# A change to a kernel

A Trainium2 kernel in raw Bass. Each change is traced through the code before it is run; then its result is given, and at the end why.

## The inputs

The reference program's inputs, by name, type and shape:

~~~text
x: float32 [4, 256, 256]
fside_BxS2xS2_0: float32 [4, 256, 256]
ctx_1024: float32 [4, 256, 128]
L0_attn_Wq: float32 [256, 256]
L0_attn_Wk: float32 [256, 256]
L0_attn_Wv: float32 [256, 256]
L0_attn_Wo: float32 [256, 256]
L0_ffn_w_gate: float32 [256, 1024]
L0_ffn_w_up: float32 [256, 1024]
L0_ffn_w_down: float32 [1024, 256]
L1_attn_norm_w: float32 [256]
L1_attn_W_skip: float32 [512, 256]
L1_attn_W_in: float32 [512, 256]
L1_attn_conv_w: float32 [512, 1, 4]
L1_attn_conv_b: float32 [512]
L1_attn_W_d1: float32 [128, 512]
L1_attn_W_d2: float32 [512, 128]
L1_attn_b_d2: float32 [512]
L1_attn_W_Bm: float32 [16, 512]
L1_attn_W_Cm: float32 [16, 512]
L1_attn_A_log: float32 [512, 16]
L1_attn_W_D: float32 [512]
L1_attn_W_out: float32 [256, 512]
L1_xattn_Wq: float32 [128, 128]
L1_xattn_bq: float32 [128]
L1_xattn_Wk: float32 [128, 128]
L1_xattn_bk: float32 [128]
L1_ffn_router_weight: float32 [32, 256]
L1_ffn_w_gate: float32 [32, 256, 96]
L1_ffn_w_up: float32 [32, 256, 96]
L1_ffn_w_down: float32 [32, 96, 256]
L1_ffn_sw_gate: float32 [256, 512]
L1_ffn_sw_up: float32 [256, 512]
L1_ffn_sw_down: float32 [512, 256]
L1_ffn_sgate_w: float32 [256, 1]
~~~

## The kernel

This version passes the check below. Parts that the changes do not touch are left out, as marked.

~~~python
from contextlib import ExitStack, contextmanager
import numpy as np
import concourse.bass as bass
from concourse import mybir
F32 = mybir.dt.float32
BF16 = mybir.dt.bfloat16
F32R = mybir.dt.float32r
ALU = mybir.AluOpType
ACT = mybir.ActivationFunctionType
AX = mybir.AxisListType
P = 128
B, S, D = 4, 256, 256
TT = S // P
KD = D // P
T = B * S
# ... lines 16 to 19 left out
EI, NS, R, KC = 512, 16, 128, 4
KE = EI // P
NX, FX, FSH = 32, 96, 512
NCH = (NX * FX + FSH) // P
SCH = FSH // P
HALF = T // 2
EPS_LN = 1e-5
EPS_Q = 1e-6
QMAX = 127.0
MAGIC = 12582912.0
ROUNDS = 6
TB = 64
NBLK = S // TB
NQ = 4
@contextmanager
def fresh_addresses(nc):
    nc.disable_value_cache = True
    yield
    nc.disable_value_cache = False
class Count:
    def __init__(self, sem, per, lanes=1):
        self.sem, self.steps, self.per = sem, per, per * lanes
    def credit(self, eng, passes=1):
        eng.sem_inc(self.sem, passes * self.per)
    def now(self, eng, i, k, lane=0):
        eng.wait_ge(self.sem, (i + 1) * self.per + lane * self.steps + k + 1)
    def before(self, eng, i, k, lane=0):
        eng.wait_ge(self.sem, i * self.per + lane * self.steps + k + 1)
    def of(self, eng, b, k):
        eng.wait_ge(self.sem, b * self.per + k + 1)
def counts(sems, lanes=1, **per):
    return [Count(sems.new(name), n, lanes) for name, n in per.items()]
def buffers(ctx, nc):
    def sb(name, shape, dt=F32):
        return ctx.enter_context(nc.sbuf_tensor(name, shape, dt))
    def ps(name, banks=1):
        return ctx.enter_context(nc.psum_tensor(name, [P, 512 * banks], F32))
    return sb, ps
class Semaphores:
    def __init__(self, nc):
        self.nc, self.used, self.stale, self.cleared = nc, [], [], []
    def new(self, name):
        self.used.append(self.nc.alloc_semaphore(name))
        return self.used[-1]
    def clear_stale(self, eng):
        for sem in self.stale:
            eng.sem_clear(sem)
        self.cleared, self.stale = self.stale, []
    def next_phase(self):
        for sem in self.cleared:
            self.nc.release_semaphore(sem)
        self.cleared, self.stale, self.used = [], self.stale + self.used, []
class Norm:
    def __init__(self, ctx, nc):
        sb, _ = buffers(ctx, nc)
        self.nc, self.sems = nc, Semaphores(nc)
        self.X = sb("X", [P, B, TT, D])
        self.XN = sb("XN", [P, B, TT, D])
        self.xnT = sb("xnT", [P, KD, T])
        self.stats = sb("ln_stats", [P, B * TT, 6])
        self.mv = sb("ln_mean_var", [P, B * TT, 2])
        self.ve = sb("ln_var_eps", [P, B * TT])
        self.rstd = sb("ln_rstd", [P, B * TT])
        self.mhalf = sb("minus_half", [P, B * TT])
# ... lines 84 to 89 stand in the diff
        sem = lambda n: nc.alloc_semaphore(n)
        self.x_loaded = [sem(f"x{b}_loaded") for b in range(B)]
        self.consts = sem("consts")
        self.stats_ready = sem("ln_stats_ready")
        self.mv_ready = sem("ln_mv_ready")
# ... lines 95 to 100 stand in the diff
        with fresh_addresses(self.nc):
            for h in range(TT):
                eng.bn_stats(self.stats[:, b * TT + h, :], self.X[:, b, h, :]).then_inc(self.stats_ready, 1)
    def aggregate(self, eng, r, b):
        n = B * TT
        for t in range(TT * b, TT * (b + 1)):
            eng.wait_ge(self.stats_ready, r * n + t + 1)
            eng.bn_aggr(self.mv[:, t, :], self.stats[:, t, :]).then_inc(self.mv_ready, 1)
    def scaled(self, eng, r, b):
        eng.wait_ge(self.rstd_ready, r * B + b + 1)
        for t in range(TT * b, TT * (b + 1)):
            eng.tensor_scalar(self.XN[:, b, t % TT, :], self.X[:, b, t % TT, :],
                              self.mv[:, t, 0:1], self.rstd[:, t:t + 1],
                              ALU.subtract, ALU.mult).then_inc(self.xn_ready, 1)
    def vector(self, eng, r, beside=None):
        for b in range(B):
            self.aggregate(eng, r, b)
        if beside is not None:
            beside()
        for b in range(B):
            self.scaled(eng, r, b)
    def rstd_of(self, eng, r, b):
        at = slice(TT * b, TT * (b + 1))
        eng.wait_ge(self.mv_ready, r * B * TT + TT * (b + 1))
        eng.tensor_scalar(self.ve[:, at], self.mv[:, at, 1], EPS_LN, None, ALU.add).then_inc(self.ve_ready, 1)
        eng.wait_ge(self.ve_ready, r * B + b + 1)
        eng.tensor_tensor(self.rstd[:, at], self.ve[:, at], self.mhalf[:, at], ALU.pow).then_inc(self.rstd_ready, 1)
    def gpsimd(self, eng, r, whole=False):
        if not whole:
            for b in range(B):
                self.rstd_of(eng, r, b)
            return
        eng.wait_ge(self.mv_ready, (r + 1) * B * TT)
        eng.tensor_scalar(self.ve[:, :], self.mv[:, :, 1], EPS_LN, None, ALU.add).then_inc(self.ve_ready, B)
        eng.wait_ge(self.ve_ready, (r + 1) * B)
        eng.tensor_tensor(self.rstd[:, :], self.ve[:, :], self.mhalf[:, :], ALU.pow).then_inc(self.rstd_ready, B)
    def turn(self, eng, r, b, bank):
        eng.wait_ge(self.xn_ready, r * B * TT + TT * (b + 1))
        for h in range(TT):
# ... lines 140 to 145 stand in the diff
    def tensor(self, eng, r, banks, src=None, ready=None, per=1):
        src = self.XN if src is None else src
        for b in range(B):
            if ready is None:
                eng.wait_ge(self.xn_ready, r * B * TT + TT * (b + 1))
            else:
                eng.wait_ge(ready, per * (b + 1))
            if b >= 2:
                eng.wait_ge(self.xnT_ready, r * B + b - 1)
            for h in range(TT):
                for k in range(KD):
                    mm = eng.transpose(banks[b % 2][:, k * S + h * P:k * S + (h + 1) * P],
                                       src[:, b, h, k * P:(k + 1) * P], self.ident[:, :])
            mm.then_inc(self.turned, 1)
    def scalar(self, eng, r, banks, scale=None, after=None):
        for b in range(B):
            eng.wait_ge(self.turned, r * B + b + 1)
            if scale is None:
                mm = eng.activation(self.xnT[:, :, b * S:(b + 1) * S],
                                    banks[b % 2][:, :].rearrange("p (k t) -> p k t", k=KD), ACT.Copy)
            else:
                for k in range(KD):
                    mm = eng.activation(self.xnT[:, k, b * S:(b + 1) * S],
                                        banks[b % 2][:, k * S:(k + 1) * S], ACT.Copy, scale=scale[:, k:k + 1])
            mm.then_inc(self.xnT_ready, 1)
            if after is not None:
                after(eng, r, b)
def split_product(eng, out, terms, start=True, stop=True):
    parts = [(a, b) for sh, sl, mh, ml in terms for a, b in ((sh, mh), (sh, ml), (sl, mh))]
    for s, (a, b) in enumerate(parts):
        mm = eng.matmul(out, a, b, start=(start and s == 0), stop=(stop and s == len(parts) - 1), skip_group_check=True)
    return mm
class SplitX:
    def __init__(self, nm, sb, name):
        self.nm = nm
        self.high, self.low = (sb(f"{name}_x_{n}", [P, KD, T], F32R) for n in ("high", "low"))
        self.high_ready, self.low_ready = (nm.sems.new(f"{name}_x_{n}_ready") for n in ("high", "low"))
    def half(self, k, i):
        return tuple(x[:, k, i * HALF:(i + 1) * HALF] for x in (self.high, self.low))
    def scalar(self, eng, r, b):
        if b % 2:
            at = slice((b - 1) * S, (b + 1) * S)
            eng.wait_ge(self.nm.xnT_ready, r * B + b + 1)
            eng.activation(self.high[:, :, at], self.nm.xnT[:, :, at], ACT.Copy).then_inc(self.high_ready, 1)
# ... lines 190 to 193 left out
    def low_of(self, eng, b, bank=None):
        eng.wait_ge(self.high_ready, b + 1)
        at = slice(b * S, (b + 1) * S)
        whole = self.nm.xnT[:, :, at] if bank is None else bank[:, :].rearrange("p (k t) -> p k t", k=KD)
        eng.tensor_tensor(self.low[:, :, at], whole, self.high[:, :, at].bitcast(F32), ALU.subtract).then_inc(self.low_ready, 1)
    def vector(self, eng):
        for i in range(2):
            at = slice(i * HALF, (i + 1) * HALF)
            eng.wait_ge(self.high_ready, i + 1)
            eng.tensor_tensor(self.low[:, :, at], self.nm.xnT[:, :, at], self.high[:, :, at].bitcast(F32),
                              ALU.subtract).then_inc(self.low_ready, 1)
# ... lines 205 to 216 left out
    sb, _ = buffers(ctx, nc)
    return {n: (sb(n, shape), nc.alloc_semaphore(f"{n}_loaded")) for n, shape in shapes}
def load_weights(eng, w, dram):
    for name, (tile, sem) in w.items():
        eng.dma_start(tile[(slice(None),) * len(tile.shape)], dram[name]).then_inc(sem, 16)
def attention(nc, nm, w, split, dram):
    with ExitStack() as ctx:
        sb, ps = buffers(ctx, nc)
        masks = sb("a_part_masks", [P, 1])
        G, GH, QK = HEADS // 4, 4, 2 * HEADS * HD
        STEPS = B * G
# ... lines 228 to 241 left out
        PJ, M, NT = ps("a_proj"), ps("a_m"), ps("a_neg_max_ps")
        sem = lambda n: nm.sems.new(n)
        masks_in, v_ones, zeroed, ones_r = (sem(f"a_{n}") for n in ("masks_in", "v_ones", "zeroed", "ones_r"))
        w_high, w_low = ({e: sem(f"a_{e}_{n}") for e in ("wq", "wk")} for n in ("high", "low"))
# ... lines 246 to 258 left out
        def widen_low(eng, name):
            high, low = wide[name]
# ... lines 261 to 287 left out
        def _(eng):
# ... lines 289 to 300 left out
            def split_share(name, share):
                tiles = w[name][0], split[f"{name}_high"], split[f"{name}_low"]
                n = FF // 2
                if name == "f_down":
                    n = n // P
                    tile, high, low = (a[:, share * n:(share + 1) * n, :] for a in tiles)
                else:
                    tile, high, low = (a[:, :, share * n:(share + 1) * n] for a in tiles)
# ... lines 309 to 320 left out
        def _(eng):
            def project(b, n):
                name, bank = ("wq", "wk")[n % 2], bank_of(b, n)
# ... lines 324 to 481 left out
        def _(eng):
# ... lines 483 to 486 left out
            def parts(b, n):
# ... lines 488 to 490 left out
                bank = bank_of(b, n)[:, :].rearrange("p (a t) -> p a t", a=2)
# ... lines 492 to 520 left out
            def add(b):
# ... lines 522 to 575 left out
        def _(eng):
# ... lines 577 to 593 left out
            def high(b, n):
# ... lines 595 to 611 left out
            def exps(step, j):
                u = GH * step + j
                eng.wait_ge(t_ps, u + 1)
                if step >= 2:
                    eng.wait_ge(pv_ps, step - 1)
                eng.activation(PT[:, step % 2, j, :, :], ST[u % 3][:, :].rearrange("p (c t) -> p c t", c=TT), ACT.Exp).then_inc(ex_r, 1)
# ... lines 618 to 656 left out
def quantised(nc, nm, w, dram):
    with ExitStack() as ctx:
        sb, ps = buffers(ctx, nc)
# ... lines 660 to 758 left out
        def _(eng):
            nm.scalar(eng, 1, K[0])
            nm.load_table(eng, ACT.Silu)
            for l in lanes:
                rs_r.of(eng, l, 0)
                for k in range(KD):
                    eng.activation(OP[:, l, k, :], nm.xnT[:, k, l * S:(l + 1) * S], ACT.Copy,
                                   scale=rs1[:, l, k:k + 1]).then_inc(op_r.sem, 1)
                for k in range(KD):
                    eng.activation(OP[:, l, 2 + k, :], fsT[:, l, k, :], ACT.Copy, scale=s1[:, l, k:k + 1]).then_inc(op_r.sem, 1)
            for l in lanes:
                rsc_r.of(eng, l, 0)
                for r in range(4):
                    tp_r.of(eng, l, r // 2)
                    eng.activation(Q1[:, l, r, :], K[l][r // 2][:, r % 2 * D:(r % 2 + 1) * D], ACT.Copy,
                                   bias=MAGIC, scale=rsc[:, l, r:r + 1]).then_inc(q1_r.sem, 1)
# ... lines 775 to 792 left out
            for l in lanes:
# ... lines 794 to 796 left out
                for r in range(4):
                    eng.activation(Q3[:, l, r, :], K[l][0][:, r * P:(r + 1) * P], ACT.Copy, bias=MAGIC,
                                   scale=rsc2[:, l, r:r + 1]).then_inc(q3_r.sem, 1)
                for r in range(2):
                    eng.activation(diag2[:, l, r, :], nm.ident[:, :], ACT.Copy, scale=sc2[:, l, 2 + r:3 + r]).then_inc(dg2_r.sem, 1)
            for l in lanes:
                b2_r.of(eng, l, 0)
                eng.activation(QT2[:, l, :, :], K[l][0][:, :].rearrange("p (r t) -> p r t", r=4), ACT.Copy,
                               bias=-MAGIC).then_inc(qt2_r.sem, 1)
# ... lines 806 to 810 left out
        def _(eng):
# ... lines 812 to 873 left out
            for l in lanes:
                yy_r.of(eng, l, 0)
                ws_r.of(eng, l, 0)
                for h in range(TT):
                    eng.scalar_tensor_tensor(yd[:, l, h, :], K[l][1][:, h * D:(h + 1) * D], sc2[:, l, h:h + 1], WS[:, l, :],
                                             ALU.mult, ALU.mult).then_inc(y_r.sem, 1)
                y_r.of(eng, l, 1)
                eng.tensor_tensor(nm.X[:, l, :, :], nm.X[:, l, :, :], yd[:, l, :, :], ALU.add).then_inc(x_r.sem, 1)
                x_r.of(eng, l, 0)
                nm.statistics(eng, 2, l)
def sparse(nc, nm, w, dram):
    with ExitStack() as ctx:
        sb, ps = buffers(ctx, nc)
# ... lines 887 to 890 left out
        W2 = sb("s_sums2", [P, 4, HALF], BF16)
        HS = sb("s_kept", [P, 4, HALF])
        HH, HL = (sb(f"s_kept_{n}", [P, 2, 4, HALF], F32R) for n in ("high", "low"))
# ... lines 894 to 897 left out
        NT, STEPS = HALF // P, 4
        g_ps, u_ps, sg_r, ab_r, h_r, c_r, w1_r, w2_r, hs_r, hh_r, hl_r, o_ps, x_added = (
            nm.sems.new(f"s_{n}") for n in ("gate_ps", "up_ps", "silu_r", "abs_r", "h_r", "wins_r", "sums1_r", "sums2_r",
                                            "kept_r", "high_r", "low_r", "down", "x_added"))
        block = ctx.enter_context(nc.Block())
        @block.gpsimd
        def _(eng):
            nm.gpsimd(eng, 2)
            nm.sems.clear_stale(eng)
            for q in range(STEPS):
                for j in range(4):
                    eng.wait_ge(hh_r, 4 * q + j + 1)
                    if q >= 2:
# ... lines 911 to 916 stand in the diff
            def gates(q, j):
                u, at = 4 * q + j, (4 * (q % 2) + j) * P
                if u >= NB:
                    eng.wait_ge(sg_r, u - NB + 1)
                    eng.wait_ge(h_r, u - NB + 1)
                for bank, name, c in ((GP[u % NB], "f_gate", g_ps), (UP[u % NB], "f_up", u_ps)):
                    split_product(eng, bank[:, :], [
                        (w[name + "_high"][:, k, at:at + P], w[name + "_low"][:, k, at:at + P],
                         *x.half(k, q // 2)) for k in range(KD)]).then_inc(c, 1)
            def downs(q):
                for j in range(4):
                    eng.wait_ge(hl_r, 4 * q + j + 1)
                    if q == 0 and j == 0:
                        eng.wait_ge(nm.xnT_ready, 3 * B)
# ... lines 931 to 933 left out
                    for t in range(NT):
                        rows = slice(t * P, (t + 1) * P)
                        mm = split_product(eng, OUT[t // 2][:, (t % 2) * D:(t % 2 + 1) * D], [
# ... lines 937 to 939 left out
            for q in range(STEPS):
                eng.wait_ge(x.low_ready, q // 2 + 1)
# ... lines 942 to 947 left out
        def _(eng):
# ... lines 949 to 955 left out
            for q in range(STEPS):
                for j in range(4):
# ... lines 958 to 967 left out
                    eng.activation(A[:, j, :], H[:, j, :], ACT.Abs).then_inc(ab_r, 1)
            highs(STEPS - 1)
        @block.vector
        def _(eng):
# ... lines 972 to 978 left out
            def add(i):
                eng.wait_ge(o_ps, 2 * i + 2)
                for n in range(2):
                    b = 2 * i + n
                    eng.tensor_tensor(nm.X[:, b, :, :], nm.X[:, b, :, :], OUT[n][:, :].rearrange("p (h f) -> p h f", h=TT),
                                      ALU.add).then_inc(x_added, 1)
# ... lines 985 to 988 left out
            for q in range(STEPS):
                for j in range(4):
# ... lines 991 to 995 left out
                    eng.tensor_tensor(H[:, j, :], SG[:, u % 2, :], UP[u % NB][:, :], ALU.mult).then_inc(h_r, 1)
                    if q == 3 and j == 1:
                        add(0)
# ... lines 999 to 1001 left out
                for j, (a, b) in enumerate(((0, 2), (5, 3), (2, 5), (4, 3))):
                    eng.tensor_tensor(W1[:, j, :], C[:, a, :], C[:, b, :], ALU.add).then_inc(w1_r, 1)
                for j, (a, b, op) in enumerate(((W1[:, 0, :], C[:, 4, :], ALU.add), (W1[:, 1, :], C[:, 0, :], ALU.subtract),
                                                (C[:, 1, :], W1[:, 2, :], ALU.subtract), (W1[:, 3, :], C[:, 1, :], ALU.add))):
                    eng.wait_ge(w1_r, 4 * q + j + 1)
                    eng.tensor_tensor(W2[:, j, :], a, b, op).then_inc(w2_r, 1)
                for j, (least, op) in enumerate(((2.0, ALU.is_ge), (1.0, ALU.is_ge), (0.0, ALU.is_ge), (1.0, ALU.is_le))):
                    eng.wait_ge(w2_r, 4 * q + j + 1)
                    if q:
# ... lines 1011 to 1032 stand in the diff
        norm_w, conv_b, b_d2 = small[:, 0:KD], small[:, KD:KD + KE], small[:, KD + KE:KD + 2 * KE]
        conv_w = small[:, KD + 4 * KE:KD + 4 * KE + KE * KC]
        a_log = small[:, KD + 4 * KE + KE * KC:]
        w_d = small[:, KD + 2 * KE:KD + 3 * KE]
# ... lines 1037 to 1061 stand in the diff
                if i == 0:
                    for m in range(2):
# ... lines 1064 to 1233 stand in the diff
        self.x2, self.gate = sb("m_x2T", [P, KE, T]), sb("m_gateT", [P, KE, T])
        self.delta = sb("m_deltaT", [P, KE, T])
        self.A = sb("m_A", [P, KE * NS])
        self.skip = sb("m_skip_diag", [P, KE, P])
        n = NS // NQ
        rows = sb("m_C", [P, 2, 2, n, S])
        third = w["m_wide"][0][:, :, :, :].rearrange("p a k e -> p (a k e)").rearrange("p (q n t) -> p q n t", q=2, n=n)
        self.C = [rows[:, 0, :, :, :], rows[:, 1, :, :, :], third]
        self.bT = sb("m_bT", [P, B, NQ, NBLK, n])
        self.c_in = [nc.alloc_semaphore(f"m_c_in{i}") for i in range(3)]
        self.c_dram = nc.dram_tensor("c_scratch", (NS, T), F32, kind="Internal").ap()
    def load_c(self, eng, m):
        n, b, half = NS // NQ, m // 2, m % 2
        rows = self.c_dram[2 * half * n:2 * (half + 1) * n, b * S:(b + 1) * S].rearrange("(q n) t -> q n t", q=2)
        eng.dma_start(self.C[m % 3], rows[None, :, :, :].to_broadcast((P, 2, n, S))).then_inc(self.c_in[m % 3], 16)
def scan(nc, nm, w, dram, keep):
    with ExitStack() as ctx:
        sb, ps = buffers(ctx, nc)
        NN = NS // NQ
        UNITS, SLOTS, PAIRS = B * KE * NQ, B * KE, B * KE * NQ // 2
# ... lines 1254 to 1256 left out
        M = sb("m_b_diag", [P, 2, NQ, NBLK, TB * NN], F32R)
# ... lines 1258 to 1268 left out
        sem = lambda n: nm.sems.new(n)
        dec_r, u_r, h_r, p_r, y_r, m_r = (sem(f"m_{n}_r") for n in ("decay", "u", "h", "p", "y", "diag"))
        dx_r, twice_r, high_r, low_r, tp_r = (sem(f"m_{n}") for n in ("dx_r", "dx_twice", "dxT_high", "dxT_low", "dxT_ps_r"))
        yT_r, o_r, x_r, comb_in = (sem(f"m_{n}") for n in ("yT_r", "o_r", "x_r", "comb_in"))
        part_r, whole_r, swapped = (sem(f"m_{n}") for n in ("y_part_r", "y_whole_r", "y_swap_r"))
# ... lines 1274 to 1277 left out
        def _(eng):
            eng.dma_start(comb[:, :], dram["comb"]).then_inc(comb_in, 16)
            keep.load_c(eng, 2)
            for m in range(3, 2 * B):
                b, half = (m - 3) // 2, (m - 3) % 2
# ... lines 1283 to 1285 left out
        def _(eng):
# ... lines 1287 to 1293 left out
            def high(p):
# ... lines 1295 to 1372 left out
        def _(eng):
            def low(p):
# ... lines 1375 to 1384 left out
            def add(b, h):
# ... lines 1386 to 1418 left out
        def _(eng):
            eng.wait_ge(w["m_out"][1], 16)
            def turn(p):
                eng.wait_ge(twice_r, p + 1)
                if p:
                    eng.wait_ge(low_r, p)
                for k in range(NBLK):
                    mm = eng.transpose(TP[:, k * P:(k + 1) * P], twice[:, p % 2, k, :, :].rearrange("p g t -> p (g t)"),
                                       nm.ident[:, :])
                mm.then_inc(tp_r, 1)
# ... lines 1429 to 1455 left out
            def whole(slot):
# ... lines 1457 to 1493 left out
def selective_scan(nc, nm, w, dram):
    with ExitStack() as ctx:
        keep = Keep(ctx, nc, w)
# ... lines 1497 to 1499 left out
def context_attention(nc, nm, w, dram):
    with ExitStack() as ctx:
        sb, ps = buffers(ctx, nc)
# ... lines 1503 to 1507 left out
        LN = [ps(f"c_ln{n}") for n in range(2)]
# ... lines 1509 to 1550 left out
        def _(eng):
            for b in range(B):
                eng.wait_ge(q_ps, b + 1)
                for n in range(2):
                    eng.activation(qkT[:, b, n, :], BANK[b][:, n * S:(n + 1) * S], ACT.Identity,
                                   bias=qk[:, 2 * P + n:2 * P + n + 1]).then_inc(qk_sb, 1)
# ... lines 1557 to 1585 left out
def experts(nc, nm, w, dram, out):
    with ExitStack() as ctx:
        sb, ps = buffers(ctx, nc)
        NT, NR, NW = B * TT, NX + 1, NX + 4
# ... lines 1590 to 1596 left out
        WH, WL = (sb(f"e_weights_{n}", [P, RING, 3 * KD * P], F32R) for n in ("high", "low"))
        x = SplitX(nm, sb, "e")
        AH, AL = (sb(f"e_act_{n}", [P, 2, HALF], F32R) for n in ("high", "low"))
# ... lines 1600 to 1605 left out
        sem = lambda n: nm.sems.new(n)
        lg_r, nmx_r, ev_r, top_r, cut_r, rest_r = (sem(f"e_{n}") for n in ("lg", "nmx", "ev", "top", "cut", "rest"))
        sh0_r, tot_r, rtot_r, sh_r, sht_ps, sht_r, sht_out, done, stored = (
# ... lines 1609 to 1672 left out
        def _(eng):
# ... lines 1674 to 1699 left out
            def chunks(i, slots, first, last):
                for u in range(2 * slots):
# ... lines 1702 to 1710 left out
                    for bank, at, cnt in ((GP[h], 0, g_ps), (UP[h], KD * P, u_ps)):
                        cols = lambda k: slice(at + k * P, at + (k + 1) * P)
# ... lines 1713 to 1726 left out
        def _(eng):
# ... lines 1728 to 1747 left out
            def high(i, u, ac, free):
# ... lines 1749 to 1770 left out
            def low_weights(i, r, first):
                wh_r.now(eng, i, r)
                if r == RING:
                    dn.now(eng, i, 1)
                elif not first:
                    dn.before(eng, i, 2 * r + 1)
                eng.tensor_tensor(WL[:, r % RING, :], W[:, r % RING, :], WH[:, r % RING, :].bitcast(F32), ALU.subtract)\
                   .then_inc(wl_r.sem, 1)
# ... lines 1779 to 1826 left out
        nm = Norm(ctx, nc)
# ... lines 1828 to 1870 left out
        "m_d1": tiles(i["L1_attn_W_d1"].T), "m_d2": c(i["L1_attn_W_d2"].T),
        "m_bc": tiles(np.concatenate([i["L1_attn_W_Bm"], i["L1_attn_W_Cm"]], axis=0).T),
# ... lines 1873 to 1880 left out
    gate = experts(i["L1_ffn_w_gate"], i["L1_ffn_sw_gate"])
# ... lines 1882 to 1898 left out
~~~

## The check

Each version is built for the chip and then run in the instruction-level simulator with its race detector on. The run must end, and the outputs must be finite and agree with the reference within bounds. A version can fail by a data race, a semaphore race, a deadlock, NaN or inf, wrong values, a read of memory that it has not written, or a refusal by the build. The simulator fills memory that was never written with NaN and refuses most reads of bytes that still belong to an earlier tile. The race detector takes semaphore waits and drains, with what follows from them, as order. Queue order serves between TensorE's matmuls and transposes, except in the row-tile case below; on another engine it does not order a compute instruction's write after an earlier compute instruction's read, whatever the distance. It also counts as data races, when nothing orders them, two engines on one PSUM bank and 32-partition quadrant, reads included; two matmuls from different row tiles of one tiling mode into one bank and quadrant; and two Pool instructions in which different Q7 cores both read or both write the same 16 partitions, the cores being counted from each operand's start partition. A wait on an engine's compute instruction covers its earlier compute instructions. Most reads of SBUF or PSUM bytes last written under another tensor's name are refused, padding included.

## Change 1, to the kernel above

~~~diff
--- before.py
+++ after.py
@@ -84,6 +84,8 @@
         self.half = sb("plus_half", [P, B * TT])
         self.warmed = sb("table_results", [P, 4])
         self.warm = 0
+        self.sq, self.ss, self.ms, self.rms = (
+            sb(f"m_{n}", [P, B * TT]) for n in ("rstd_sq", "mean_sq", "mean_sq_eps", "rms"))
         self.recip_w = sb("q_recip_w", [P, B, 3])
         self.ident = sb("identity", [P, P])
         self.ones = sb("ones", [P, P])
@@ -95,6 +97,7 @@
         self.ve_ready = sem("ln_ve_ready")
         self.rstd_ready = sem("ln_rstd_ready")
         self.xn_ready = sem("ln_xn_ready")
+        self.ms_ready, self.rms_ready, self.xr_ready = (sem(f"ln_{n}_ready") for n in ("ms", "rms", "xr"))
         self.turned = sem("ln_turned")
         self.xnT_ready = sem("ln_xnT_ready")
     def statistics(self, eng, r, b):
@@ -140,6 +143,27 @@
             for k in range(KD):
                 mm = eng.transpose(bank[:, k * S + h * P:k * S + (h + 1) * P], self.XN[:, b, h, k * P:(k + 1) * P], self.ident[:, :])
         mm.then_inc(self.turned, 1)
+    def roots(self, eng, part):
+        at, r, done = slice(TT * 2 * part, TT * 2 * (part + 1)), 3, 2 * (part + 1)
+        eng.wait_ge(self.mv_ready, r * B * TT + TT * done)
+        eng.tensor_scalar(self.ve[:, at], self.mv[:, at, 1], EPS_LN, None, ALU.add).then_inc(self.ve_ready, 2)
+        eng.wait_ge(self.ve_ready, r * B + done)
+        eng.tensor_tensor(self.rstd[:, at], self.ve[:, at], self.mhalf[:, at], ALU.pow).then_inc(self.rstd_ready, 2)
+        eng.wait_ge(self.rstd_ready, r * B + done)
+        eng.tensor_tensor(self.sq[:, at], self.rstd[:, at], self.rstd[:, at], ALU.mult).then_inc(self.ms_ready, 1)
+        eng.wait_ge(self.ms_ready, 3 * part + 1)
+        eng.tensor_tensor(self.ss[:, at], self.sq[:, at], self.mv[:, at, 1], ALU.mult).then_inc(self.ms_ready, 1)
+        eng.wait_ge(self.ms_ready, 3 * part + 2)
+        eng.tensor_scalar(self.ms[:, at], self.ss[:, at], EPS_LN, None, ALU.add).then_inc(self.ms_ready, 1)
+        eng.wait_ge(self.ms_ready, 3 * part + 3)
+        eng.tensor_tensor(self.rms[:, at], self.ms[:, at], self.mhalf[:, at], ALU.pow).then_inc(self.rms_ready, 2)
+    def second(self, eng, b):
+        XR = self.xnT[:, :, :].rearrange("p k (b f) -> p (k b) f", b=2).rearrange("p b (h f) -> p b h f", h=TT)
+        eng.wait_ge(self.rms_ready, b + 1)
+        eng.wait_ge(self.xn_ready, 3 * B * TT + TT * (b + 1))
+        for t in range(TT * b, TT * (b + 1)):
+            eng.tensor_scalar(XR[:, b, t % TT, :], self.XN[:, b, t % TT, :], self.rms[:, t:t + 1], None,
+                              ALU.mult).then_inc(self.xr_ready, 1)
     def load_table(self, eng, function):
         self.warm += 1
         eng.activation(self.warmed[:, self.warm - 1:self.warm], self.ones[:, 0:1], function)
@@ -911,6 +935,7 @@
                         eng.wait_ge(o_ps, q - 1)
                     eng.tensor_tensor(HL[:, q % 2, j, :], HS[:, j, :], HH[:, q % 2, j, :].bitcast(F32),
                                       ALU.subtract).then_inc(hl_r, 1)
+            nm.roots(eng, 0)
         @block.tensor
         def _(eng):
             nm.tensor(eng, 2, OUT)
@@ -1011,22 +1036,27 @@
                         eng.wait_ge(hl_r, 4 * q)
                     eng.scalar_tensor_tensor(HS[:, j, :], W2[:, j, :], least, H[:, j, :], op, ALU.mult).then_inc(hs_r, 1)
             statistics(0)
+            for b in range(2):
+                nm.aggregate(eng, 3, b)
+            for b in range(2):
+                nm.scaled(eng, 3, b)
+            for b in range(2):
+                nm.second(eng, b)
             add(1)
             statistics(1)
+            for b in range(2, 4):
+                nm.aggregate(eng, 3, b)
 def scan_inputs(nc, nm, w, dram, keep):
     with ExitStack() as ctx:
         sb, ps = buffers(ctx, nc)
-        NT = B * TT
-        sq, ss, ms, rms = (sb(f"m_{n}", [P, NT]) for n in ("rstd_sq", "mean_sq", "mean_sq_eps", "rms"))
-        XR = sb("m_xr", [P, B, TT, D])
+        XR = nm.xnT[:, :, :].rearrange("p k (b f) -> p (k b) f", b=2).rearrange("p b (h f) -> p b h f", h=TT)
         x = SplitX(nm, sb, "m")
         w_high, w_low = ({name: sb(f"{name}_{n}", [P, KD, EI], F32R) for name in ("m_in", "m_skip")} for n in ("high", "low"))
         w_high_ready, w_low_ready = nm.sems.new("m_w_high"), nm.sems.new("m_w_low")
         cin = sb("m_conv_in", [P, 2, 2, S + KC - 1])
         cv = sb("m_conv", [P, 2, 2, S])
         d1 = sb("m_d1T", [P, HALF])
-        az, lz = sb("m_abs_z", [P, HALF]), sb("m_ln_z", [P, 2, HALF])
-        ez = lambda e: XR[:, e, :, :].rearrange("p h f -> p (h f)")
+        az, ez, lz = sb("m_abs_z", [P, HALF]), sb("m_exp_z", [P, KE, HALF]), sb("m_ln_z", [P, 2, HALF])
         bc = sb("m_bcT", [2 * NS, T])
         b_parts = sb("m_b_parts", [NS, 2 * NBLK, 2, TB], F32R)
         small = w["m_small"][0]
@@ -1037,25 +1067,22 @@
         IN, SK = [ps(f"m_in{n}") for n in range(2)], [ps(f"m_skip{n}") for n in range(2)]
         D2 = [ps(f"m_d2_{n}") for n in range(2)]
         D1, BC = ps("m_d1_ps"), ps("m_bc_ps")
+        LN = (D2[0], D2[1], D1, BC)
         sem = lambda n: nm.sems.new(n)
-        ms_ready, rms_ready, xr_ready = sem("m_ms"), sem("m_rms_r"), sem("m_xr_r")
-        a_ready, padded, bc_out = sem("m_a"), sem("m_pad"), sem("m_bc_out")
-        (in_ps, sk_ps, d1_ps, d2_ps, bc_ps, cin_r, x2_r, gt_r, d1_r, bc_r, az_r, ez_r, lz_r, cv_r, tap_r, rz_r,
-         dl_r, bh_r, bl_r, bt_ps, bt_r) = cs = counts(
-            nm.sems, m_in_ps=4, m_sk_ps=4, m_d1p=1, m_d2p=4, m_bcp=1, m_cin_r=4, m_x2_r=4, m_gt_r=4, m_d1r=1,
-            m_bc_r=1, m_az_r=4, m_ez_r=4, m_lz_r=4, m_cv_r=4, m_tap_r=12, m_rz_r=4, m_dl_r=4,
-            m_b_high=1, m_b_low=1, m_bT_ps=1, m_bT_r=2)
-        pe = [in_ps, sk_ps, d1_ps, d2_ps, bc_ps, bt_ps]
-        act = [cin_r, x2_r, gt_r, d1_r, bc_r, az_r, ez_r, lz_r, bh_r, bt_r]
+        a_ready, padded, bc_out = (sem(f"m_{n}") for n in ("a", "pad", "bc_out"))
+        in_ps, sk_ps, d1_ps, d2_ps, bc_ps, bt_ps = (sem(f"m_{n}_ps") for n in ("in", "sk", "d1", "d2", "bc", "bT"))
+        cin_r, gt_r, cv_r, tap_r, x2_r, d1_r, bc_r, bh_r, bl_r, bt_r = (
+            sem(f"m_{n}_r") for n in ("cin", "gate", "conv", "tap", "x2", "d1", "bc", "b_high", "b_low", "bT"))
+        az_r, ez_r, rz_r, lz_r, dl_r = (sem(f"m_{n}_r") for n in ("abs", "exp", "relu", "ln", "delta"))
         block = ctx.enter_context(nc.Block())
         def half(t, e, i):
-            return t[:, e, bass.ds(i * HALF, HALF)]
+            return t[:, e, i * HALF:(i + 1) * HALF]
         def b_rows(i):
-            return bc[0:NS, bass.ds(i * HALF, HALF)].rearrange("p (k t) -> p k t", t=TB)
+            return bc[0:NS, i * HALF:(i + 1) * HALF].rearrange("p (k t) -> p k t", t=TB)
         @block.sync
         def _(eng):
             for i in range(2):
-                bc_r.now(eng, i, 0)
+                eng.wait_ge(bc_r, i + 1)
                 at = slice(i * HALF, (i + 1) * HALF)
                 eng.dma_start(keep.c_dram[:, at], bc[NS:2 * NS, at]).then_inc(bc_out, 16)
                 eng.wait_ge(bc_out, 16 * (i + 1))
@@ -1064,170 +1091,240 @@
                         keep.load_c(eng, m)
         @block.gpsimd
         def _(eng):
+            nm.roots(eng, 1)
             eng.memset(cin[:, :, :, 0:KC - 1], 0.0).then_inc(padded, 1)
-            nm.gpsimd(eng, 3, whole=True)
-            eng.wait_ge(nm.rstd_ready, 4 * B)
-            eng.tensor_tensor(sq[:, :], nm.rstd[:, :], nm.rstd[:, :], ALU.mult).then_inc(ms_ready, 1)
-            eng.wait_ge(ms_ready, 1)
-            eng.tensor_tensor(ss[:, :], sq[:, :], nm.mv[:, :, 1], ALU.mult).then_inc(ms_ready, 1)
-            eng.wait_ge(ms_ready, 2)
-            eng.tensor_scalar(ms[:, :], ss[:, :], EPS_LN, None, ALU.add).then_inc(ms_ready, 1)
-            eng.wait_ge(ms_ready, 3)
-            eng.tensor_tensor(rms[:, :], ms[:, :], nm.mhalf[:, :], ALU.pow).then_inc(rms_ready, 1)
-            d1_r.now(eng, 0, 0)
-            eng.wait_ge(nm.xn_ready, 4 * NT)
+            nm.sems.clear_stale(eng)
+            eng.wait_ge(d1_r, 1)
+            eng.wait_ge(nm.xn_ready, 4 * B * TT)
             eng.tensor_tensor(nm.X[:, :, :, :], nm.X[:, :, :, :], nm.XN[:, :, :, :], ALU.add)
-            nm.sems.clear_stale(eng)
         @block.tensor
         def _(eng):
-            for c in pe:
-                c.credit(eng)
-            nm.tensor(eng, 3, D2, XR, xr_ready, TT)
-            for name in ("m_d1", "m_d2", "m_bc"):
-                eng.wait_ge(w[name][1], 16)
-            eng.wait_ge(w_low_ready, 2)
-            with eng.Fori(0, 2) as i:
-                eng.wait_ge(x.low_ready, i + 1)
+            def turn(b):
+                eng.wait_ge(nm.xr_ready, TT * (b + 1))
+                for h in range(TT):
+                    for k in range(KD):
+                        mm = eng.transpose(LN[b][:, k * S + h * P:k * S + (h + 1) * P], XR[:, b, h, k * P:(k + 1) * P],
+                                           nm.ident[:, :])
+                mm.then_inc(nm.turned, 1)
+            def gates(i, e):
+                u, cols = KE * i + e, slice(e * P, (e + 1) * P)
+                eng.wait_ge(x.low_ready, 2 * i + 2)
+                for n, (bank, name, out, used) in enumerate(((IN[e % 2], "m_in", in_ps, cin_r), (SK[e % 2], "m_skip", sk_ps, gt_r))):
+                    eng.wait_ge(w_low_ready, n + 1)
+                    if u >= 2:
+                        eng.wait_ge(used, u - 1)
+                    split_product(eng, bank[:, :], [
+                        (w_high[name][:, k, cols], w_low[name][:, k, cols], x.half(k, i)[0], x.half(k, i)[1])
+                        for k in range(KD)]).then_inc(out, 1)
+            def delta_in(i):
+                if i:
+                    eng.wait_ge(d1_r, i)
                 for e in range(KE):
-                    for bank, name, out_c, used in ((IN[e % 2], "m_in", in_ps, cin_r), (SK[e % 2], "m_skip", sk_ps, gt_r)):
-                        (used.now(eng, i, e - 2) if e >= 2 else used.before(eng, i, e + 2))
-                        cols = slice(e * P, (e + 1) * P)
-                        split_product(eng, bank[:, :], [
-                            (w_high[name][:, k, cols], w_low[name][:, k, cols], half(x.high, k, i), half(x.low, k, i))
-                            for k in range(KD)]).then_inc(out_c.sem, 1)
-            with eng.Fori(0, 2) as i:
-                d1_r.before(eng, i, 0)
+                    eng.wait_ge(x2_r, KE * i + e + 1)
+                    mm = eng.matmul(D1[:, :], w["m_d1"][0][:, e, :], half(keep.x2, e, i), start=(e == 0), stop=(e == KE - 1))
+                mm.then_inc(d1_ps, 1)
+            def states(i, lo, hi):
+                if i and lo == 0:
+                    eng.wait_ge(bt_r, 2 * i)
+                for e in range(lo, hi):
+                    eng.wait_ge(x2_r, KE * i + e + 1)
+                    mm = eng.matmul(BC[0:2 * NS, :], w["m_bc"][0][:, e, :], half(keep.x2, e, i), start=(e == 0),
+                                    stop=(e == KE - 1))
+                if hi == KE:
+                    mm.then_inc(bc_ps, 1)
+            def delta_out(i):
+                eng.wait_ge(d1_r, i + 1)
                 for e in range(KE):
-                    x2_r.now(eng, i, e)
-                    mm = eng.matmul(D1[:, :], w["m_d1"][0][:, e, :], half(keep.x2, e, i), start=(e == 0), stop=(e == KE - 1))
-                mm.then_inc(d1_ps.sem, 1)
-                bt_r.before(eng, i, 1)
-                for e in range(KE):
-                    with fresh_addresses(nc):
-                        mm = eng.matmul(BC[0:2 * NS, :], w["m_bc"][0][:, e, :], half(keep.x2, e, i), start=(e == 0),
-                                        stop=(e == KE - 1))
-                mm.then_inc(bc_ps.sem, 1)
-                d1_r.now(eng, i, 0)
-                for e in range(KE):
-                    if e >= 2:
-                        az_r.now(eng, i, e - 2)
-                        rz_r.now(eng, i, e - 2)
-                    else:
-                        az_r.before(eng, i, e + 2)
-                        rz_r.before(eng, i, e + 2)
-                    if e == KE - 1:
-                        bc_r.now(eng, i, 0)
-                        bl_r.now(eng, i, 0)
+                    u = KE * i + e
+                    if u >= 2:
+                        eng.wait_ge(az_r, u - 1)
+                        eng.wait_ge(rz_r, u - 1)
                     eng.matmul(D2[e % 2][:, :], w["m_d2"][0][:, e * P:(e + 1) * P], d1[:, :], start=True,
-                               stop=True).then_inc(d2_ps.sem, 1)
+                               stop=True).then_inc(d2_ps, 1)
+            def turn_b(i):
+                eng.wait_ge(bc_r, i + 1)
+                eng.wait_ge(bl_r, i + 1)
                 for k in range(2 * NBLK):
                     mm = eng.transpose(BC[:, k * NS:(k + 1) * NS],
                                        b_parts[:, k, :, :].bitcast(F32).rearrange("p g t -> p (g t)"), nm.ident[0:NS, 0:NS])
-                mm.then_inc(bt_ps.sem, 1)
+                mm.then_inc(bt_ps, 1)
+            turn(0)
+            turn(1)
+            gates(0, 0)
+            turn(2)
+            gates(0, 1)
+            turn(3)
+            gates(0, 2)
+            gates(0, 3)
+            gates(1, 0)
+            gates(1, 1)
+            for name in ("m_d1", "m_d2", "m_bc"):
+                eng.wait_ge(w[name][1], 16)
+            delta_in(0)
+            states(0, 0, KE)
+            gates(1, 2)
+            gates(1, 3)
+            turn_b(0)
+            delta_out(0)
+            delta_in(1)
+            states(1, 0, 2)
+            delta_out(1)
+            states(1, 2, KE)
+            turn_b(1)
         @block.scalar
         def _(eng):
-            for c in act:
-                c.credit(eng)
+            def x_high(b):
+                eng.wait_ge(nm.turned, 3 * B + b + 1)
+                for k in range(KD):
+                    op = eng.activation(x.high[:, k, b * S:(b + 1) * S], LN[b][:, k * S:(k + 1) * S], ACT.Copy,
+                                        scale=norm_w[:, k:k + 1])
+                op.then_inc(x.high_ready, 1)
+            def gate(u):
+                i, e = u // KE, u % KE
+                eng.wait_ge(in_ps, u + 1)
+                if u >= 2:
+                    eng.wait_ge(cv_r, u - 1)
+                eng.activation(cin[:, e % 2, :, KC - 1:], IN[e % 2][:, :].rearrange("p (b t) -> p b t", b=2),
+                               ACT.Copy).then_inc(cin_r, 1)
+                eng.wait_ge(sk_ps, u + 1)
+                eng.activation(half(keep.gate, e, i), SK[e % 2][:, :], ACT.Silu).then_inc(gt_r, 1)
+            def convolved(u):
+                i, e = u // KE, u % KE
+                eng.wait_ge(cv_r, u + 1)
+                eng.activation(half(keep.x2, e, i), cv[:, e % 2, :, :].rearrange("p b t -> p (b t)"),
+                               ACT.Silu, bias=conv_b[:, e:e + 1]).then_inc(x2_r, 1)
+            def keep_d1(i):
+                eng.wait_ge(d1_ps, i + 1)
+                if i:
+                    eng.wait_ge(d2_ps, KE * i)
+                eng.activation(d1[:, :], D1[:, :], ACT.Copy).then_inc(d1_r, 1)
+            def keep_bc(i):
+                eng.wait_ge(bc_ps, i + 1)
+                eng.activation(bc[:, i * HALF:(i + 1) * HALF], BC[0:2 * NS, :], ACT.Copy).then_inc(bc_r, 1)
+                eng.wait_ge(bc_r, i + 1)
+                if i:
+                    eng.wait_ge(bt_ps, i)
+                eng.activation(b_parts[:, :, 0, :], b_rows(i), ACT.Copy).then_inc(bh_r, 1)
+            def keep_bt(i):
+                eng.wait_ge(bt_ps, i + 1)
+                for n in range(2):
+                    turned = BC[:, n * NBLK * NS:(n + 1) * NBLK * NS].rearrange("p (k q n) -> p q k n", k=NBLK, q=NQ)
+                    eng.activation(keep.bT[:, 2 * i + n, :, :, :], turned, ACT.Copy).then_inc(bt_r, 1)
+            def exps(i):
+                for e in range(KE):
+                    u = KE * i + e
+                    eng.wait_ge(d2_ps, u + 1)
+                    if u:
+                        eng.wait_ge(ez_r, u)
+                    eng.activation(az[:, :], D2[e % 2][:, :], ACT.Abs, bias=b_d2[:, e:e + 1]).then_inc(az_r, 1)
+                    eng.wait_ge(az_r, u + 1)
+                    if i:
+                        eng.wait_ge(lz_r, KE * (i - 1) + e + 1)
+                    eng.activation(ez[:, e, :], az[:, :], ACT.Exp, scale=-1.0).then_inc(ez_r, 1)
+            def logs(i):
+                for e in range(KE):
+                    u = KE * i + e
+                    eng.wait_ge(ez_r, u + 1)
+                    if u >= 2:
+                        eng.wait_ge(dl_r, u - 1)
+                    eng.activation(lz[:, e % 2, :], ez[:, e, :], ACT.Ln, bias=1.0).then_inc(lz_r, 1)
+            eng.sem_inc(nm.xnT_ready, B)
             eng.wait_ge(w["m_wide"][1], 16)
+            eng.wait_ge(w["m_small"][1], 16)
             for n, name in enumerate(("m_in", "m_skip")):
                 eng.activation(w_high[name][:, :, :], w["m_wide"][0][:, n, :, :], ACT.Copy).then_inc(w_high_ready, 1)
-            eng.wait_ge(w["m_small"][1], 16)
+                x_high(n)
+            nm.load_table(eng, ACT.Silu)
+            gate(0)
+            x_high(2)
+            gate(1)
+            convolved(0)
+            x_high(3)
+            for u in range(2, KE + 2):
+                gate(u)
+                convolved(u - 1)
+            convolved(KE + 1)
+            keep_d1(0)
+            keep_bc(0)
+            gate(KE + 2)
+            gate(KE + 3)
+            convolved(KE + 2)
+            convolved(KE + 3)
+            keep_bt(0)
+            exps(0)
             eng.activation(keep.A[:, :], a_log, ACT.Exp).then_inc(a_ready, 1)
+            keep_d1(1)
+            logs(0)
             for e in range(KE):
                 eng.activation(keep.skip[:, e, :], nm.ident[:, :], ACT.Copy, scale=w_d[:, e:e + 1])
-            nm.scalar(eng, 3, D2, norm_w, after=x.scalar)
-            nm.load_table(eng, ACT.Silu)
-            with eng.Fori(0, 2) as i:
-                for e in range(KE):
-                    in_ps.now(eng, i, e)
-                    (cv_r.now(eng, i, e - 2) if e >= 2 else cv_r.before(eng, i, e + 2))
-                    eng.activation(cin[:, e % 2, :, KC - 1:], IN[e % 2][:, :].rearrange("p (b t) -> p b t", b=2),
-                                   ACT.Copy).then_inc(cin_r.sem, 1)
-                    sk_ps.now(eng, i, e)
-                    eng.activation(half(keep.gate, e, i), SK[e % 2][:, :], ACT.Silu).then_inc(gt_r.sem, 1)
-                    if e:
-                        cv_r.now(eng, i, e - 1)
-                        eng.activation(half(keep.x2, e - 1, i), cv[:, (e - 1) % 2, :, :].rearrange("p b t -> p (b t)"),
-                                       ACT.Silu, bias=conv_b[:, e - 1:e]).then_inc(x2_r.sem, 1)
-                cv_r.now(eng, i, KE - 1)
-                eng.activation(half(keep.x2, KE - 1, i), cv[:, (KE - 1) % 2, :, :].rearrange("p b t -> p (b t)"),
-                               ACT.Silu, bias=conv_b[:, KE - 1:KE]).then_inc(x2_r.sem, 1)
-            with eng.Fori(0, 2) as i:
-                d1_ps.now(eng, i, 0)
-                d2_ps.before(eng, i, 3)
-                eng.activation(d1[:, :], D1[:, :], ACT.Copy).then_inc(d1_r.sem, 1)
-                bc_ps.now(eng, i, 0)
-                eng.activation(bc[:, bass.ds(i * HALF, HALF)], BC[0:2 * NS, :], ACT.Copy).then_inc(bc_r.sem, 1)
-                bc_r.now(eng, i, 0)
-                bt_ps.before(eng, i, 0)
-                with fresh_addresses(nc):
-                    eng.activation(b_parts[:, :, 0, :], b_rows(i), ACT.Copy).then_inc(bh_r.sem, 1)
-                for e in range(KE):
-                    d2_ps.now(eng, i, e)
-                    (ez_r.now(eng, i, e - 1) if e else ez_r.before(eng, i, KE - 1))
-                    eng.activation(az[:, :], D2[e % 2][:, :], ACT.Abs, bias=b_d2[:, e:e + 1]).then_inc(az_r.sem, 1)
-                    az_r.now(eng, i, e)
-                    lz_r.before(eng, i, e)
-                    eng.activation(ez(e), az[:, :], ACT.Exp, scale=-1.0).then_inc(ez_r.sem, 1)
-                for e in range(KE):
-                    ez_r.now(eng, i, e)
-                    (dl_r.now(eng, i, e - 2) if e >= 2 else dl_r.before(eng, i, e + 2))
-                    eng.activation(lz[:, e % 2, :], ez(e), ACT.Ln, bias=1.0).then_inc(lz_r.sem, 1)
-                bt_ps.now(eng, i, 0)
-                for n in range(2):
-                    turned = BC[:, n * NBLK * NS:(n + 1) * NBLK * NS].rearrange("p (k q n) -> p q k n", k=NBLK, q=NQ)
-                    with fresh_addresses(nc):
-                        eng.activation(keep.bT[:, bass.ds(2 * i + n, 1), :, :, :].rearrange("p a q k n -> p (a q) k n"), turned,
-                                       ACT.Copy).then_inc(bt_r.sem, 1)
+            exps(1)
+            keep_bc(1)
+            logs(1)
+            keep_bt(1)
         @block.vector
         def _(eng):
-            for c in cs:
-                if c not in pe + act:
-                    c.credit(eng)
             def low_weights(n, name):
                 eng.wait_ge(w_high_ready, n + 1)
                 eng.tensor_tensor(w_low[name][:, :, :], w["m_wide"][0][:, n, :, :], w_high[name][:, :, :].bitcast(F32),
                                   ALU.subtract).then_inc(w_low_ready, 1)
-            nm.vector(eng, 3, beside=lambda: low_weights(0, "m_in"))
-            eng.wait_ge(rms_ready, 1)
-            for t in range(NT):
-                eng.wait_ge(nm.xn_ready, 3 * NT + t + 1)
-                eng.tensor_scalar(XR[:, t // TT, t % TT, :], nm.XN[:, t // TT, t % TT, :], rms[:, t:t + 1], None,
-                                  ALU.mult).then_inc(xr_ready, 1)
+            def x_low(b):
+                eng.wait_ge(x.high_ready, b + 1)
+                at = slice(b * S, (b + 1) * S)
+                for k in range(KD):
+                    op = eng.scalar_tensor_tensor(x.low[:, k, at], LN[b][:, k * S:(k + 1) * S], norm_w[:, k:k + 1],
+                                                  x.high[:, k, at].bitcast(F32), ALU.mult, ALU.subtract)
+                op.then_inc(x.low_ready, 1)
+            def convolution(u):
+                i, e = u // KE, u % KE
+                eng.wait_ge(cin_r, u + 1)
+                if u >= 2:
+                    eng.wait_ge(x2_r, u - 1)
+                eng.tensor_scalar(cv[:, e % 2, :, :], cin[:, e % 2, :, 0:S], conv_w[:, e * KC:e * KC + 1], None,
+                                  ALU.mult).then_inc(tap_r, 1)
+                for q in range(1, KC):
+                    eng.wait_ge(tap_r, 3 * u + q)
+                    eng.scalar_tensor_tensor(cv[:, e % 2, :, :], cin[:, e % 2, :, q:q + S],
+                                             conv_w[:, e * KC + q:e * KC + q + 1], cv[:, e % 2, :, :],
+                                             ALU.mult, ALU.add).then_inc(cv_r if q == KC - 1 else tap_r, 1)
+            def b_low(i):
+                eng.wait_ge(bh_r, i + 1)
+                eng.tensor_tensor(b_parts[:, :, 1, :], b_rows(i), b_parts[:, :, 0, :].bitcast(F32), ALU.subtract).then_inc(bl_r, 1)
+            def relu_z(i):
+                for e in range(KE):
+                    eng.wait_ge(d2_ps, KE * i + e + 1)
+                    eng.wait_ge(az_r, KE * i + e + 1)
+                    eng.tensor_scalar(half(keep.delta, e, i), D2[e % 2][:, :], b_d2[:, e:e + 1], 0.0, ALU.add, ALU.max)\
+                       .then_inc(rz_r, 1)
+            def delta(i):
+                for e in range(KE):
+                    eng.wait_ge(lz_r, KE * i + e + 1)
+                    eng.wait_ge(rz_r, KE * i + e + 1)
+                    eng.tensor_tensor(half(keep.delta, e, i), half(keep.delta, e, i), lz[:, e % 2, :], ALU.add).then_inc(dl_r, 1)
+            low_weights(0, "m_in")
+            for b in (2, 3):
+                nm.scaled(eng, 3, b)
+            x_low(0)
             low_weights(1, "m_skip")
-            x.vector(eng)
+            x_low(1)
+            nm.second(eng, 2)
+            nm.second(eng, 3)
             eng.wait_ge(padded, 1)
+            convolution(0)
+            x_low(2)
+            convolution(1)
+            x_low(3)
+            for u in range(2, KE + 2):
+                convolution(u)
+            b_low(0)
+            convolution(KE + 2)
+            convolution(KE + 3)
+            relu_z(0)
             eng.wait_ge(a_ready, 1)
             eng.tensor_scalar(keep.A[:, :], keep.A[:, :], -1.0, None, ALU.mult).then_inc(a_ready, 1)
-            def relu_z(i, e):
-                d2_ps.now(eng, i, e)
-                az_r.now(eng, i, e)
-                eng.tensor_scalar(half(keep.delta, e, i), D2[e % 2][:, :], b_d2[:, e:e + 1], 0.0, ALU.add, ALU.max)\
-                   .then_inc(rz_r.sem, 1)
-            def delta(i, e):
-                lz_r.now(eng, i, e)
-                rz_r.now(eng, i, e)
-                eng.tensor_tensor(half(keep.delta, e, i), half(keep.delta, e, i), lz[:, e % 2, :], ALU.add).then_inc(dl_r.sem, 1)
-            with eng.Fori(0, 2) as i:
-                for e in range(KE):
-                    cin_r.now(eng, i, e)
-                    (x2_r.now(eng, i, e - 2) if e >= 2 else x2_r.before(eng, i, e + 2))
-                    eng.tensor_scalar(cv[:, e % 2, :, :], cin[:, e % 2, :, 0:S], conv_w[:, e * KC:e * KC + 1], None,
-                                      ALU.mult).then_inc(tap_r.sem, 1)
-                    for q in range(1, KC):
-                        tap_r.now(eng, i, 3 * e + q - 1)
-                        eng.scalar_tensor_tensor(cv[:, e % 2, :, :], cin[:, e % 2, :, q:q + S],
-                                                 conv_w[:, e * KC + q:e * KC + q + 1], cv[:, e % 2, :, :],
-                                                 ALU.mult, ALU.add).then_inc((cv_r if q == KC - 1 else tap_r).sem, 1)
-            with eng.Fori(0, 2) as i:
-                bh_r.now(eng, i, 0)
-                with fresh_addresses(nc):
-                    eng.tensor_tensor(b_parts[:, :, 1, :], b_rows(i), b_parts[:, :, 0, :].bitcast(F32),
-                                      ALU.subtract).then_inc(bl_r.sem, 1)
-                for e in range(KE):
-                    relu_z(i, e)
-                for e in range(KE):
-                    delta(i, e)
+            delta(0)
+            relu_z(1)
+            b_low(1)
+            delta(1)
 class Keep:
     def __init__(self, ctx, nc, w):
         sb, _ = buffers(ctx, nc)
~~~

### Trace

1. Hunks in order.
- `Norm.__init__`: four `[P, 8]` F32 tiles `sq, ss, ms, rms` and three persistent semaphores `ms_ready, rms_ready, xr_ready`.
- `Norm.roots(part)` (Pool) and `Norm.second(b)` (Vector). `second` writes `XR`, a view of `xnT`.
- `sparse`: Pool ends with `roots(0)`. Vector gains aggregate, scaled and second for batches 0 and 1, then aggregate for 2 and 3.
- `scan_inputs` buffers: tile `m_xr` goes, `XR` becomes the `xnT` view, `ez` gets its own tile, `LN = (D2[0], D2[1], D1, BC)`.
- `scan_inputs` semaphores: `Count` objects and credits become plain semaphores, and loops are unrolled.
- Sync, Pool, Tensor, Scalar and Vector streams of `scan_inputs` are rewritten.

2. Space and shapes. `m_xr` was 4·2·256·4 = 8192 bytes per partition, and `ez` `[P, 4, 512]` F32 is 8192. The four small tiles move from the phase to `Norm`, at 32 bytes each. The view merges `k` (stride 1024) with `b` (stride 512) into four rows of 512, then 2 × 256, so the merge is legal. `XR[:, 0:2]` is the `k=0` plane and `XR[:, 2:4]` the `k=1` plane. PSUM stays at eight banks.

3. Counts of `roots`. Round 3 begins with `mv_ready` 24, `ve_ready` 12, `rstd_ready` 12.
- Part 0 waits for `mv_ready` 28, raises `ve_ready` and `rstd_ready` to 14, steps `ms_ready` through 1, 2, 3, and raises `rms_ready` to 2.
- Part 1 waits for 32, then 16 and 16, then `ms_ready` 4, 5, 6, and `rms_ready` 4.
- `scaled(3, b)` waits for `rstd_ready` 13 to 16, and `second` for `rms_ready` 1 to 4.
- Each dependent Pool pair has a wait. Round 4 starts from 16, as before.

4. Does `sparse` overwrite live data?
- `mv` and `rstd`: Vector's round-2 `scaled` reads precede the r=3 aggregates. Their `xn_ready` is met by Tensor, whose work returns to Vector through `turned` and the scalar path. Pool's `ve` rewrite waits for `mv_ready` 28, which comes after those.
- `XN`: the round-2 transposes are behind the same chain.
- `xnT`: `gates` waits on `x.low_ready` 2 for q=2 and 3, so the split reads of `xnT` precede products whose results Vector consumes at q=3, before `second(0)`.
- `XN` to `second`: `wait_ge(self.xn_ready, 3 * B * TT + TT * (b + 1))` closes it at 26 and 28.
- `mv` written by Vector and read by Vector's `scaled` is ordered through `mv_ready` to Pool and `rstd_ready` back.
- The inner `statistics(0)` definition and its wait are left out; it is unchanged.

5. Can `sparse` lock? Vector at `scaled(3, 0)` needs `roots(0)`, which follows Pool's last `hh_r` wait (16). That needs Scalar's `highs(3)` and the `hs_r` increments that Vector issued earlier. Nothing there needs `add(1)`, so it proceeds.

6. Start of `scan_inputs`. `turn(0)` and `turn(1)` wait for `xr_ready` 2 and 4, already met. Scalar's `x_high(0)` waits for `turned` 13 and reads `D2[0]`. Vector's `x_low(0)` waits for `high_ready` 1, so two engines never read that bank together. `norm_w` is reached by Vector through `high_ready`, after Scalar's `m_small` wait. `x_low` has one PSUM tensor, `x.high` is in SBUF, and the scalar is a pointer: legal. The Trainium skill's PSUM page says a second PSUM tensor input would read as zeros; there is none.

7. Are the four LN banks reused too soon? `D1`, `BC` and `D2` are next written by `delta_in(0)`, `states(0, …)` and `delta_out(0)`. All follow `gates(1, 0)`, whose `eng.wait_ge(x.low_ready, 2 * i + 2)` demands 4, that is all four `x_low`. The missing wait of `delta_out` at u=0 and 1 is covered by this.

8. Gates and convolution. At u=2, `gates` waits for `cin_r` and `gt_r` 1; at u=7, 6. Scalar `gate(7)` waits for `cv_r` 6, that is convolution 5, the last reader of `cin[1]`. Convolution u waits for `x2_r` u−1, which frees `cv[u%2]`. Taps: u=7 starts at 21, its first op makes 22 and q=1 waits for 22, q=2 for 23, q=3 for 24, and the last increments `cv_r`. The pad is behind `padded`.

9. First-half order for deadlock.
- Tensor: gates(0,0), turn(2), gates(0,1), turn(3), gates(0,2), (0,3), (1,0), (1,1).
- Scalar: gate 0, x_high 2, gate 1, convolved 0, x_high 3, then gate u and convolved u−1.
- Vector: second 2 and 3, convolution 0, x_low 2, convolution 1, x_low 3, then 2 to 5.
- `turn(2)` needs `xr_ready` 6, for which Vector needs only `x_high(1)`, low weights and Pool. `gates(1,0)` needs x_low 3, which needs x_high 3, then turn(3). Each wait points back.

10. Middle. `delta_in(0)` needs `x2_r` 4. Scalar's `keep_bc(0)` feeds `b_low(0)`, then `turn_b(0)`. Tensor does gates(1,2) and (1,3) before it, needing `cin_r` 5 and 6, already done by gates 4 and 5. `keep_bt(0)` waits for `bt_ps` 1, before `exps(0)`; `delta_out(0)` is behind `turn_b(0)`, so no cycle.

11. Second half. `keep_d1(1)` waits for `d1_ps` 2 and `d2_ps` 4, so `d1` is free. `states(1, 0, 2)` waits for `bt_r` 2, freeing BC; the group then stays open across `delta_out(1)` on the other banks. As the PSUM page gives it, `first_mm` clears only the bank and quadrants it writes, so the later two matmuls still accumulate. `delta_out(1)` at u=6 needs `rz_r` 5, so Vector must pass `delta(0)`, which needs `lz_r` 4; `logs(0)` precedes `exps(1)` on Scalar. It closes.

12. Remaining buffers.
- `lz`: `logs(1)` u=4 waits for `dl_r` 3, the reader of `lz[0]` at u=2.
- `ez`: `exps(1)` waits for `lz_r` e+1.
- `az`: waits for `ez_r` u.
- D2 readers: Vector's `relu_z` waits for `az_r`, so Scalar and Vector never share a bank.
- `b_parts` second use: Scalar waits for `bt_ps` 1, and Vector's write follows `bh_r` 2.
- Pool's `X += XN` waits for `xn_ready` 32, after all `scaled` reads of X; `second` only reads `XN`, so the two agree.

13. Totals for later rounds. `turned` reaches 16 by four `turn`s. `xnT_ready` reaches 16 by `eng.sem_inc(nm.xnT_ready, B)`, with no waiter inside the phase. `clear_stale` moves earlier within the same block and touches only earlier phases' semaphores.

14. Names. The new semaphore names include `m_d1_ps` and `m_bc_ps`, the same strings as two PSUM tensors. Whether the builder keeps one name table for both is not shown, so no finding rests on it.

15. Weighing: no fault was reached. The riskiest new access is `second` writing over `xnT` inside `sparse`, closed by `eng.wait_ge(x.low_ready, q // 2 + 1)` ahead of the products consumed before it. Next is the LN banks' reuse, closed by the `gates` wait for `low_ready` 4. The forecast is a pass, with the shared names as the residual doubt.

Verdict before the run: it passes the check (chance of passing: 83 in 100).

### Result

The version passed the check. It also gave the right result on a Trainium2 chip.

## Why change 1 passed

A near version deadlocked:

~~~text
DeadlockException: Deadlock detected!
simulate(): machine quiescent with 33 timeline(s) still parked — deadlock:
  core 0 I-7231: parked on SemWait { wait: SyncWait { sync_type: semaphore, id: 114, ant_name: Some("ln_xnT_ready"), wait_mode: sem_ge_imm, wait_value: Some(17), wait_reg: None }, receive_overhead_ns: 29 }
  core 0 I-7309: parked on SemWait { wait: SyncWait { sync_type: semaphore, id: 113, ant_name: Some("ln_turned"), wait_mode: sem_ge_imm, wait_value: Some(17), wait_reg: None }, receive_overhead_ns: 8 }
[cut]
~~~

From that version to this one:

~~~diff
--- before.py
+++ after.py
@@ -1070,5 +1070,5 @@
         LN = (D2[0], D2[1], D1, BC)
         sem = lambda n: nm.sems.new(n)
-        xr_turned, a_ready, padded, bc_out = (sem(f"m_{n}") for n in ("xr_turned", "a", "pad", "bc_out"))
+        a_ready, padded, bc_out = (sem(f"m_{n}") for n in ("a", "pad", "bc_out"))
         in_ps, sk_ps, d1_ps, d2_ps, bc_ps, bt_ps = (sem(f"m_{n}_ps") for n in ("in", "sk", "d1", "d2", "bc", "bT"))
         cin_r, gt_r, cv_r, tap_r, x2_r, d1_r, bc_r, bh_r, bl_r, bt_r = (
@@ -1106,5 +1106,5 @@
                         mm = eng.transpose(LN[b][:, k * S + h * P:k * S + (h + 1) * P], XR[:, b, h, k * P:(k + 1) * P],
                                            nm.ident[:, :])
-                mm.then_inc(xr_turned, 1)
+                mm.then_inc(nm.turned, 1)
             def gates(i, e):
                 u, cols = KE * i + e, slice(e * P, (e + 1) * P)
@@ -1175,5 +1175,5 @@
         def _(eng):
             def x_high(b):
-                eng.wait_ge(xr_turned, b + 1)
+                eng.wait_ge(nm.turned, 3 * B + b + 1)
                 for k in range(KD):
                     op = eng.activation(x.high[:, k, b * S:(b + 1) * S], LN[b][:, k * S:(k + 1) * S], ACT.Copy,
@@ -1229,4 +1229,5 @@
                         eng.wait_ge(dl_r, u - 1)
                     eng.activation(lz[:, e % 2, :], ez[:, e, :], ACT.Ln, bias=1.0).then_inc(lz_r, 1)
+            eng.sem_inc(nm.xnT_ready, B)
             eng.wait_ge(w["m_wide"][1], 16)
             eng.wait_ge(w["m_small"][1], 16)
~~~

The phase could most easily have broken in the running totals of two persistent semaphores. `turned` and `xnT_ready` live in `Norm`, and their users wait for totals counted by round, such as `eng.wait_ge(self.turned, r * B + b + 1)` in `scalar` and `eng.wait_ge(self.xnT_ready, r * B + b - 1)` in `tensor`. The change removes round 3's `nm.tensor` and `nm.scalar` calls, which had added 4 to each.

The passing version restores both amounts: `mm.then_inc(nm.turned, 1)` in four `turn`s brings `turned` from 12 to 16, and `eng.sem_inc(nm.xnT_ready, B)` brings `xnT_ready` to 16. Round 4's first values, 17, can then be reached.

The near version signalled its transposes on `xr_turned` and had no `sem_inc`. Both persistent semaphores entered round 4 short by 4. The message shows one instruction parked on `ln_xnT_ready` at 17 and one on `ln_turned` at 17. Even the full 4 that a round adds to each would reach only 16, so 17 is never met. Which instruction each parked id is cannot be read from the printed lines; `r * B + b + 1` at r=4, b=0 gives 17, so round 4's scalar side is likely for `ln_turned`.

The deciding rule, waits on cumulative totals, comes from the code.

The trace in hindsight. Step 13 decided it: it recounted both semaphores to 16 and named the `sem_inc`. The closing step ranked other places as riskiest, `second` over `xnT` and the LN banks, and did not rank this total.

Step 9's "convolution 1, x_low 3, then 2 to 5" agrees with Vector's `range(2, KE + 2)`, which is 2 to 5. Step 11's "u=6 needs `rz_r` 5" recounts correctly: `u - 1` is 5.



Step 5 rested partly on left-out `sparse` lines (`highs`), and step 4 on the left-out body of `statistics(0)`. The result settles step 14's doubt: the shared names `m_d1_ps` and `m_bc_ps` build.

To carry over. When a change replaces a shared helper's call with its own code, recount what that call added to each persistent semaphore and check that later rounds' cumulative waits can still be met, even when nothing in the phase itself waits on it.
